# A change to a kernel

A Trainium2 kernel in raw Bass. Each change is traced through the code before it is run; then its result is given, and at the end why.

## The inputs

The reference program's inputs, by name, type and shape:

~~~text
L0_attn_hidden_states: float32 [8, 512, 128]
L0_attn_W_in: float32 [128, 256]
L0_attn_W_xproj: float32 [128, 40]
L0_attn_W_dt: float32 [8, 128]
L0_attn_b_dt: float32 [128]
L0_attn_A_log: float32 [128, 16]
L0_attn_D: float32 [128]
L0_attn_W_out: float32 [256, 128]
L0_attn_K_x: float32 [128, 1, 4]
L0_attn_b_x: float32 [128]
L0_attn_K_z: float32 [128, 1, 4]
L0_attn_b_z: float32 [128]
L0_ffn_router_w: float32 [16, 128]
L0_ffn_bias: float32 [16]
L0_ffn_gate_w: float32 [16, 128, 128]
L0_ffn_up_w: float32 [16, 128, 128]
L0_ffn_down_w: float32 [16, 128, 128]
L0_ffn_sh_gate_w: float32 [128, 256]
L0_ffn_sh_up_w: float32 [128, 256]
L0_ffn_sh_down_w: float32 [256, 128]
~~~

## The kernel

This version passes the check below. Parts that the changes do not touch are left out, as marked.

~~~python
import numpy as np
import concourse.bass as bass
from concourse import mybir
from contextlib import ExitStack
FP32 = mybir.dt.float32
F32R = mybir.dt.float32r
BF16 = mybir.dt.bfloat16
ALU = mybir.AluOpType
ACT = mybir.ActivationFunctionType
AX = mybir.AxisListType
P = 128
D = 128
BATCH, SEQ = 8, 512
TT = SEQ // P
E, NSH = 16, 2
NE = E + NSH
GROUPS, TOP_EXPERTS, TOP_GROUPS = 4, 4, 2
EPG = E // GROUPS
ROUTE_SCALE = 2.5
NS, RANK, TAPS = 16, 8, 4
EPS = 1e-5
LAG = 3
PARTS = 3
PAIRS = NS // 2
# ... lines 25 to 27 left out
LN_STEPS = 2 * TT + 1
def run(pieces):
    for _ in pieces:
        pass
class Steps:
    def __init__(self, eng, sem, base):
        self.eng, self.sem, self.base, self.n = eng, sem, base, 0
    def do(self, ins):
        ins.then_inc(self.sem, 1)
        self.n += 1
    def settle(self):
        self.eng.wait_ge(self.sem, self.base + self.n)
    def settle_apart(self):
        self.settle()
        self.eng.sem_inc(self.sem, 1)
        self.n += 1
def program(nc, x_in, w_in, w_xproj, w_dt, b_dt, a_log, d_skip, w_out, k_x, b_x, k_z, b_z,
            router_w, route_bias, gate_w, up_w, down_w, sh_gate_w, sh_up_w, sh_down_w, out):
    ctx = ExitStack()
    with ctx:
        def sb(name, shape, dt=FP32):
            return ctx.enter_context(nc.sbuf_tensor(name, shape, dt))
        def sem(name):
            return ctx.enter_context(nc.semaphore(name))
        x_sb = sb("x_sb", [P, BATCH + 3, TT, D])
        ident = sb("ident", [P, P])
        ident_bf = sb("ident_bf", [P, P], BF16)
        w_hi = sb("w_hi", [P, NE, 3, P], F32R)
        w_lo = sb("w_lo", [P, NE, 3, P], F32R)
        stage = sb("stage", [P, NE, 3, P])
        xn = sb("xn", [P, TT, D])
        stats = sb("stats", [P, TT, 6])
        mean_var = sb("mean_var", [P, TT, 2])
        var_eps = sb("var_eps", [P, TT])
        rstd = sb("rstd", [P, TT])
        minus_half = sb("minus_half", [P, TT])
        bank = [ctx.enter_context(nc.psum_tensor(f"bank{n}", [P, 2, SEQ], FP32)) for n in range(4)]
        router_sb = sb("router_sb", [P, E])
        bias_sb = sb("bias_sb", [P, TT, E])
        sel_e = sb("sel_e", [P, E, P], BF16)
        before = sb("before", [P, GROUPS, GROUPS])
        same_tile = sb("same_tile", [P, TT, E])
        xt = sb("xt", [P, SEQ])
        sg = sb("sg", [P, 2, SEQ])
        act = sb("act", [P, 2, SEQ])
        act_hi = sb("act_hi", [P, 3, SEQ], F32R)
        act_lo = sb("act_lo", [P, 3, SEQ], F32R)
        out_t = sb("out_t", [P, SEQ])
        c_t = sb("c_t", [P, SEQ], BF16)
        c_parts = sb("c_parts", [P, TT, P], BF16)
        th = sb("th", [P, TT, E])
        score = sb("score", [P, TT, E])
        biased = sb("biased", [P, TT, E])
        pair_sum = sb("pair_sum", [P, TT * GROUPS, 6])
        g_score = sb("g_score", [P, TT, GROUPS])
        g_ge = sb("g_ge", [P, TT, GROUPS, GROUPS])
        g_gt = sb("g_gt", [P, TT, GROUPS, GROUPS])
        g_rank = sb("g_rank", [P, TT * GROUPS])
# ... lines 86 to 96 left out
        w_in_sb = sb("w_in_sb", [P, 2, P])
        taps_row = sb("taps_row", [P, 2, P, TAPS])
        w_tap = sb("w_tap", [P, 2, TAPS, P])
        w_xp = sb("w_xp", [P, RANK + 2 * NS])
        w_xp_t = sb("w_xp_t", [RANK, P])
        w_dt_sb = sb("w_dt_sb", [RANK, P])
# ... lines 103 to 106 left out
        b_dt_sb = sb("b_dt_sb", [P, 1])
        d_sb = sb("d_sb", [P, 1])
        a_log_sb = sb("a_log_sb", [P, NS])
        a_neg = sb("a_neg", [P, NS])
        log_consts = sb("log_consts", [P, 2 * len(LOG1P)])
        sel_n = sb("sel_n", [P, 2 * NS, P], BF16)
        x_pad = sb("x_pad", [P, SEQ + TAPS - 1])
        u = [sb(f"u{n}", [P, SEQ]) for n in range(2)]
        z = [sb(f"z{n}", [P, SEQ]) for n in range(2)]
        delta = [sb(f"delta{n}", [P, SEQ]) for n in range(2)]
        du = [sb(f"du{n}", [P, SEQ]) for n in range(2)]
        bc_parts = [sb(f"bc_parts{n}", [P, SEQ], BF16) for n in range(2)]
        y_sb = sb("y_sb", [P, SEQ])
        setup = Setup(nc, ctx, dict(locals()))
        moe_phase(nc, ctx, "f1", dict(locals()), setup, None)
        mamba_phase(nc, ctx, dict(locals()), setup)
        moe_phase(nc, ctx, "f2", dict(locals()), None, out)
class Setup:
    CHUNKS = [(0, NSH)] + [(NSH + n, NSH + n + 4) for n in range(0, E, 4)]
    def __init__(self, nc, ctx, m):
        self.nc, self.m = nc, m
        def sem(name):
            return ctx.enter_context(nc.semaphore(name))
        self.x_first, self.x_rest = sem("x_first"), sem("x_rest")
        self.router_loaded, self.small_loaded = sem("router_loaded"), sem("small_loaded")
        self.experts_loaded = [sem(f"experts_loaded{n}") for n in range(len(self.CHUNKS))]
        self.idents, self.halves, self.selects = sem("idents"), sem("halves"), sem("selects")
        self.zeroed = sem("zeroed")
        self.hi_done, self.lo_done, self.taps_done = sem("hi_done"), sem("lo_done"), sem("taps_done")
        self.xp_pe, self.xp_act, self.a_step = sem("xp_pe"), sem("xp_act"), sem("a_step")
    def load(self, sp):
        m = self.m
        x_sb, stage, x_in = m["x_sb"], m["stage"], m["x_in"]
        sp.dma_start(x_sb[:, 1], x_in[0].rearrange("(t p) d -> p t d", p=P)).then_inc(self.x_first, 16)
        sp.dma_start(m["router_sb"][:, :], m["router_w"]).then_inc(self.router_loaded, 16)
        sp.dma_start(m["bias_sb"][:, :, :],
                     m["route_bias"].partition_broadcast(P).unsqueeze(1).broadcast_to([P, TT, E])
                     ).then_inc(self.router_loaded, 16)
        for (a, b), done in zip(self.CHUNKS, self.experts_loaded):
            if a == 0:
                srcs = (m["sh_gate_w"].rearrange("d (q f) -> d q f", q=NSH),
                        m["sh_up_w"].rearrange("d (q f) -> d q f", q=NSH),
                        m["sh_down_w"].rearrange("(q f) d -> f q d", q=NSH))
            else:
                srcs = [m[n][a - NSH:b - NSH].rearrange("e r c -> r e c") for n in ("gate_w", "up_w", "down_w")]
            for n, src in enumerate(srcs):
                sp.dma_start(stage[:, a:b, n, :], src).then_inc(done, 16)
        sp.dma_start(x_sb[:, 2:BATCH + 1], x_in[1:BATCH].rearrange("b (t p) d -> p b t d", p=P)
                     ).then_inc(self.x_rest, 16)
        small = [(m["w_in_sb"][:, :, :], m["w_in"].rearrange("d (h c) -> d h c", h=2)),
                 (m["taps_row"][:, 0].rearrange("p c k -> p (c k)"), m["k_x"].partition_broadcast(P)),
                 (m["taps_row"][:, 1].rearrange("p c k -> p (c k)"), m["k_z"].partition_broadcast(P)),
                 (m["w_xp"][:, :], m["w_xproj"]), (m["w_dt_sb"][:, :], m["w_dt"]),
                 (m["w_out_sb"][:, :, :], m["w_out"].rearrange("(h c) d -> c h d", h=2)),
                 (m["b_x_sb"][:, :], m["b_x"]), (m["b_z_sb"][:, :], m["b_z"]), (m["b_dt_sb"][:, :], m["b_dt"]),
                 (m["d_sb"][:, :], m["d_skip"]), (m["a_log_sb"][:, :], m["a_log"])]
        for dst, src in small:
            sp.dma_start(dst, src).then_inc(self.small_loaded, 16)
        self.small = 16 * len(small)
    def wait_small(self, eng):
        eng.wait_ge(self.small_loaded, self.small)
    def pool_first(self, pool):
        nc, m = self.nc, self.m
        for v in (m["ident"], m["ident_bf"]):
            nc.gpsimd.memset(v[:], 0.0).then_inc(self.idents, 1)
        nc.gpsimd.memset(m["before"][:], 1.0).then_inc(self.idents, 1)
        nc.gpsimd.memset(m["minus_half"][:], -0.5).then_inc(self.halves, 1)
        pool.wait_ge(self.idents, 3)
        for v in (m["ident"], m["ident_bf"]):
            nc.gpsimd.affine_select(out=v[:], in_=v[:], compare_op=ALU.not_equal, fill=1.0, base=0,
                                    pattern=[[-1, P]], channel_multiplier=1).then_inc(self.idents, 1)
        nc.gpsimd.affine_select(out=m["before"][:], in_=m["before"][:], compare_op=ALU.is_gt, fill=0.0, base=0,
                                pattern=[[1, GROUPS], [-1, GROUPS]], channel_multiplier=0).then_inc(self.idents, 1)
        pool.wait_ge(self.halves, 1)
    def pool_second(self, pool):
        nc, m = self.nc, self.m
        steps = Steps(pool, self.selects, 0)
        for v, rows in ((m["sel_e"], E), (m["sel_n"], 2 * NS)):
            steps.do(nc.gpsimd.memset(v[:], 0.0))
            for part in range(PARTS):
                steps.settle()
                steps.do(nc.gpsimd.affine_select(out=v[:], in_=v[:], compare_op=ALU.not_equal, fill=1.0,
                                                 base=-part * rows, pattern=[[-1, rows], [0, P]],
                                                 channel_multiplier=1))
        self.wait_small(pool)
        for h in range(2):
            for k in range(TAPS):
                nc.gpsimd.tensor_tensor(m["w_tap"][:, h, k, :], m["w_in_sb"][:, h, :], m["taps_row"][:, h, :, k],
                                        ALU.mult).then_inc(self.taps_done, 1)
    def act_high_parts(self, ae):
        for (a, b), done in zip(self.CHUNKS, self.experts_loaded):
            ae.wait_ge(done, 48)
            self.nc.scalar.activation(self.m["w_hi"][:, a:b], self.m["stage"][:, a:b], ACT.Copy
                                      ).then_inc(self.hi_done, 1)
    def dve_low_parts(self, dve):
        for n, (a, b) in enumerate(self.CHUNKS):
            dve.wait_ge(self.hi_done, n + 1)
            flat = lambda v: v[:, a:b].rearrange("p e n c -> p (e n c)")
            self.nc.vector.tensor_tensor(flat(self.m["w_lo"]), flat(self.m["stage"]),
                                         flat(self.m["w_hi"]).bitcast(FP32), ALU.subtract).then_inc(self.lo_done, 1)
    def dve_zeros(self, dve):
        nc, m = self.nc, self.m
        zero = Steps(dve, self.zeroed, 0)
        for v in (m["x_sb"][:, 0], m["x_sb"][:, BATCH + 1:], m["c_parts"][:], m["act_hi"][:].bitcast(FP32),
                  m["act_lo"][:].bitcast(FP32), m["x_pad"][:, 0:1], m["x_pad"][:, SEQ + 1:SEQ + TAPS - 1],
                  m["bc_parts"][0][:], m["bc_parts"][1][:], m["u"][1][:], m["z"][1][:], m["y_sb"][:]):
            zero.do(nc.vector.memset(v, 0.0))
        zero.do(nc.vector.memset(m["same_tile"][:], 1.0))
        for n, (a, b) in enumerate(LOG1P):
            if n == len(LOG1P) - 1:
                b *= LOG1P_SCALE
            zero.do(nc.vector.memset(m["log_consts"][:, 2 * n:2 * n + 1], a))
            zero.do(nc.vector.memset(m["log_consts"][:, 2 * n + 1:2 * n + 2], b))
        zero.settle()
        zero.do(nc.vector.memset(m["same_tile"][:, :, 0:1], 0.0))
        zero.settle()
    def pe_delta_weight(self, pe, bank):
        nc, m = self.nc, self.m
        self.wait_small(pe)
        nc.tensor.transpose(bank[0:RANK, 0, 0:P], m["w_xp"][:, 0:RANK], m["ident"][:, :]).then_inc(self.xp_pe, 1)
        pe.wait_ge(self.xp_act, 1)
        nc.tensor.matmul(bank[:, 1, 0:P], m["w_xp_t"][:, :], m["w_dt_sb"][:, :], start=True,
                         stop=True).then_inc(self.xp_pe, 1)
    def act_delta_weight(self, ae, bank):
        nc, m = self.nc, self.m
        ae.wait_ge(self.xp_pe, 1)
        nc.scalar.activation(m["w_xp_t"][:, :], bank[0:RANK, 0, 0:P], ACT.Copy).then_inc(self.xp_act, 1)
        ae.wait_ge(self.xp_pe, 2)
        nc.scalar.activation(m["w_delta"][:, :], bank[:, 1, 0:P], ACT.Copy).then_inc(self.xp_act, 1)
    def act_decay_rates(self, ae):
        nc, m = self.nc, self.m
        nc.scalar.activation(m["a_neg"][:, :], m["a_log_sb"][:, :], ACT.Exp).then_inc(self.a_step, 1)
        ae.wait_ge(self.a_step, 1)
        nc.scalar.mul(m["a_neg"][:, :], m["a_neg"][:, :], -1.0).then_inc(self.a_step, 1)
        ae.wait_ge(self.a_step, 2)
def norm_stats(nc, steps, x_sb, slot, stats, mean_var, var_eps, ready):
    for t in range(TT):
        steps.do(nc.vector.bn_stats(stats[:, t, :], x_sb[:, slot, t, :]))
    yield
    steps.settle_apart()
    for t in range(TT):
        steps.do(nc.vector.bn_aggr(mean_var[:, t, :], stats[:, t, :]))
    steps.settle()
    nc.vector.tensor_scalar(var_eps[:, :], mean_var[:, :, 1], EPS, None, ALU.add).then_inc(ready, 1)
    yield
def norm_apply(nc, x_sb, slot, xn, mean_var, rstd, done):
    for t in range(TT):
        nc.vector.tensor_scalar(xn[:, t, :], x_sb[:, slot, t, :], mean_var[:, t, 0:1], rstd[:, t:t + 1],
                                ALU.subtract, ALU.mult).then_inc(done, 1)
def moe_phase(nc, ctx, tag, m, setup, out):
    (x_sb, ident, ident_bf, w_hi, w_lo, xn, stats, mean_var, var_eps, rstd, minus_half, bank, router_sb,
     bias_sb, sel_e, before, same_tile, xt, sg, act, act_hi, act_lo, out_t, c_t, c_parts, th,
     score, biased, pair_sum, g_score, g_ge, g_gt, g_rank, g_in, masked, top8, above, tied, n_above, tie_at,
     picked, total, comb, rest) = (m[n] for n in (
         "x_sb ident ident_bf w_hi w_lo xn stats mean_var var_eps rstd minus_half bank router_sb bias_sb "
         "sel_e before same_tile xt sg act act_hi act_lo out_t c_t c_parts th score biased "
         "pair_sum g_score g_ge g_gt g_rank g_in masked top8 above tied n_above tie_at picked total comb "
         "rest").split())
# ... lines 265 to 267 left out
    def sem(name):
        return ctx.enter_context(nc.semaphore(f"{tag}_{name}"))
# ... lines 270 to 283 left out
    ROUTE_STEPS = 34
    with (nc.sbuf_tensor(f"{tag}_x_hi", [P, 2, SEQ], F32R) as x_hi,
          nc.sbuf_tensor(f"{tag}_x_lo", [P, 2, SEQ], F32R) as x_lo, nc.Block() as block):
        @block.sync
        def _(sp):
            if setup:
                setup.load(sp)
            if out is not None:
                rows = out.rearrange("b (t p) d -> b p t d", p=P)
                with sp.Fori(0, BATCH) as i:
                    sp.wait_ge(x_added, i + 2)
                    sp.dma_start(rows[i], x_sb[:, i + 1]).then_inc(stored, 16)
                sp.wait_ge(stored, 16 * BATCH)
        @block.gpsimd
        def _(pool):
            def norm_root(r):
                pool.wait_ge(var_ready, r + 1)
                nc.gpsimd.tensor_tensor(rstd[:, :], var_eps[:, :], minus_half[:, :], ALU.pow).then_inc(rstd_ready, 1)
            if setup:
                setup.pool_first(pool)
            norm_root(0)
            if setup:
                setup.pool_second(pool)
            with pool.Fori(0, BATCH // 2) as turn:
                for q in range(2):
                    i = turn * 2 + q
                    for k in range(NE):
                        if k == 3:
                            norm_root(i + 1)
                        g = i * NE + k
                        pool.wait_ge(hi_ready, g + 1)
                        nc.gpsimd.tensor_tensor(act_lo[:, k % 3], act[:, k % 2], act_hi[:, k % 3].bitcast(FP32),
                                                ALU.subtract).then_inc(lo_ready, 1)
        @block.scalar
        def _(ae):
            nc.scalar.preload_act_table_set("silu_and_others")
            def copy_xt(r):
                ae.wait_ge(xt_ready, r + 1)
                nc.scalar.activation(xt[:, :], misc, ACT.Copy).then_inc(xt_copied, 1)
            def tanh(r):
                ae.wait_ge(logits_ready, r + 1)
                nc.scalar.activation(th[:].rearrange("p t e -> p (t e)"), misc[:, 0:TT * E], ACT.Tanh,
                                     scale=0.5).then_inc(tanh_ready, 1)
            def read_acc(i):
                nc.scalar.activation(out_t[:, :], acc, ACT.Copy, scale=0.5).then_inc(acc_read, 1)
            copy_xt(0)
            tanh(0)
            if setup:
                setup.act_high_parts(ae)
            with ae.Fori(0, BATCH // 2) as turn:
                for q in range(2):
                    i = turn * 2 + q
                    for k in range(NE):
                        g = i * NE + k
                        if k == 1:
                            ae.wait_ge(ct_ready, i + 1)
                            nc.scalar.activation(c_t[:, :], misc_bf[:, 0:SEQ], ACT.Copy).then_inc(ct_copied, 1)
                        ae.wait_ge(h_ready, g + 1)
                        ae.wait_ge(act_ready, g + 1)
                        nc.scalar.activation(sg[:, k % 2], h_bank[:, k % 2], ACT.Silu).then_inc(sg_ready, 1)
                        for j in ([k - 1] if k else []) + ([k] if k == NE - 1 else []):
                            ae.wait_ge(act_ready, i * NE + j + 3)
                            ae.wait_ge(down_done, i * NE + j + LAG - 1)
                            nc.scalar.activation(act_hi[:, j % 3], act[:, j % 2], ACT.Copy).then_inc(hi_ready, 1)
                        if k == LAG - 1:
                            ae.wait_ge(down_done, i * NE + LAG + 1)
                            read_acc(i)
                        if k == 6:
# ... lines 352 to 355 left out
            if setup:
                setup.act_delta_weight(ae, c_bank)
            ae.wait_ge(down_done, BATCH * NE + LAG + 1)
            ae.wait_ge(ot_ready, BATCH)
            read_acc(BATCH)
        @block.vector
        def _(dve):
            dve.sem_inc(sg_ready, 2)
            dve.sem_inc(w_done, 2)
            dve.sem_inc(act_ready, 2)
            dve.sem_inc(lo_ready, LAG)
            dve.sem_inc(down_done, 1)
            def stats_of(r, slot):
                steps = Steps(dve, norm_step, r * LN_STEPS)
                return norm_stats(nc, steps, x_sb, slot, stats, mean_var, var_eps, var_ready)
            def apply_to(r, slot):
                dve.wait_ge(rstd_ready, r + 1)
                norm_apply(nc, x_sb, slot, xn, mean_var, rstd, xn_ready)
            def route(r, first=False):
                s = Steps(dve, route_step, r * ROUTE_STEPS)
                flat = lambda a: a[:].rearrange("p t e -> p (t e)")
                grouped = lambda a: a[:].rearrange("p t (g e) -> p (t g) e", g=GROUPS)
                gs = g_score[:].rearrange("p t g -> p (t g)")
                dve.wait_ge(tanh_ready, r + 1)
                s.do(nc.vector.tensor_scalar(flat(score), flat(th), 0.5, 0.5, ALU.mult, ALU.add))
                s.settle()
                s.do(nc.vector.tensor_tensor(flat(biased), flat(score), flat(bias_sb), ALU.add))
                s.settle()
                yield
# ... lines 385 to 420 left out
                yield
                fourth = top8[:, :, TOP_EXPERTS - 1:TOP_EXPERTS].broadcast_to([P, TT, E])
                s.do(nc.vector.tensor_tensor(above[:], masked[:], fourth, ALU.is_gt))
                s.do(nc.vector.tensor_tensor(tied[:], masked[:], fourth, ALU.is_equal))
                s.settle()
                s.do(nc.vector.tensor_reduce(n_above[:], above[:], AX.X, ALU.add))
                s.do(nc.vector.tensor_tensor_scan(flat(tie_at), flat(same_tile), flat(tied), 0.0,
                                                  ALU.mult, ALU.add))
                s.settle()
                s.do(nc.vector.tensor_tensor(tie_at[:], tie_at[:],
                                             n_above[:].unsqueeze(2).broadcast_to([P, TT, E]), ALU.add))
                s.settle()
                s.do(nc.vector.scalar_tensor_tensor(flat(picked), flat(tie_at), float(TOP_EXPERTS), flat(tied),
                                                    ALU.is_le, ALU.mult))
                s.settle()
# ... lines 436 to 447 left out
                s.do(nc.vector.scalar_tensor_tensor(comb[:], picked[:], ROUTE_SCALE,
                                                    total[:].unsqueeze(2).broadcast_to([P, TT, E]),
                                                    ALU.mult, ALU.mult))
                s.settle()
                yield
                if not first:
                    dve.wait_ge(ct_ready, r)
                s.do(nc.vector.tensor_copy(c_parts[:, :, 0:E], comb[:]))
                s.settle()
                s.do(nc.vector.tensor_tensor(rest[:], comb[:], c_parts[:, :, 0:E], ALU.subtract))
                s.settle()
                s.do(nc.vector.tensor_copy(c_parts[:, :, E:2 * E], rest[:]))
                s.settle()
                nc.vector.tensor_tensor(c_parts[:, :, 2 * E:3 * E], rest[:], c_parts[:, :, E:2 * E],
                                        ALU.subtract).then_inc(parts_ready, 1)
                assert s.n == ROUTE_STEPS, s.n
                yield
            def split_x(r, q):
                dve.wait_ge(xt_copied, r + 1)
                nc.vector.tensor_copy(x_hi[:, q], xt[:, :]).then_inc(x_split, 1)
                yield
                dve.wait_ge(x_split, 2 * r + 1)
                nc.vector.tensor_tensor(x_lo[:, q], xt[:, :], x_hi[:, q].bitcast(FP32),
                                        ALU.subtract).then_inc(x_split, 1)
                yield
            def add_rows(i):
                dve.wait_ge(ot_ready, i + 1)
                nc.vector.tensor_tensor(x_sb[:, i], x_sb[:, i], misc.rearrange("p (t d) -> p t d", t=TT),
                                        ALU.add).then_inc(x_added, 1)
            if setup:
                dve.wait_ge(setup.x_first, 16)
            run(stats_of(0, 1))
            if setup:
                setup.dve_zeros(dve)
            apply_to(0, 1)
            if setup:
                dve.wait_ge(setup.router_loaded, 32)
                dve.wait_ge(setup.idents, 6)
            run(split_x(0, 0))
            run(route(0, first=True))
            if setup:
                setup.dve_low_parts(dve)
                dve.wait_ge(setup.x_rest, 16)
            with dve.Fori(0, BATCH // 2) as turn:
                for q in range(2):
                    i = turn * 2 + q
                    norming, routing, splitting = stats_of(i + 1, i + 2), route(i + 1), split_x(i + 1, 1 - q)
                    for k in range(NE):
                        g = i * NE + k
                        dve.wait_ge(sg_ready, g + 3)
                        if k >= NSH:
                            r = i * E + (k - NSH)
                            dve.wait_ge(cb_ready, r + 1)
                            nc.vector.tensor_tensor(sg[:, k % 2], sg[:, k % 2], c_bank[:, k % 2],
                                                    ALU.mult).then_inc(w_done, 1)
                        dve.wait_ge(u_ready, g + 1)
                        if k >= NSH:
                            dve.wait_ge(w_done, r + 3)
                        dve.wait_ge(lo_ready, g + LAG - 1)
                        nc.vector.tensor_tensor(act[:, k % 2], sg[:, k % 2], u_bank[:, k % 2],
                                                ALU.mult).then_inc(act_ready, 1)
                        if k in (1, 2):
                            next(norming)
                        if k == 4:
                            dve.wait_ge(xt_ready, i + 1)
                            apply_to(i + 1, i + 2)
                        if k == 5:
                            add_rows(i)
# ... lines 516 to 519 left out
                        if 9 <= k <= 16:
                            next(routing)
            add_rows(BATCH)
            dve.wait_ge(x_added, BATCH + 1)
        @block.tensor
        def _(pe):
            def transpose_xn(r):
                pe.wait_ge(xn_ready, TT * (r + 1))
                for t in range(TT):
                    last = nc.tensor.transpose(misc[:, t * P:(t + 1) * P], xn[:, t, :], ident[:, :])
                last.then_inc(xt_ready, 1)
            def logits(r):
                pe.wait_ge(xt_copied, r + 1)
                for t in range(TT):
                    last = nc.tensor.matmul(misc[:, t * E:(t + 1) * E], xt[:, t * P:(t + 1) * P],
                                            router_sb[:, :], start=True, stop=True)
                last.then_inc(logits_ready, 1)
            def transpose_parts(r):
                pe.wait_ge(tanh_ready, r + 1)
                pe.wait_ge(parts_ready, r + 1)
                for t in range(TT):
                    last = nc.tensor.transpose(misc_bf[:, t * P:(t + 1) * P], c_parts[:, t, :], ident_bf[:, :])
                last.then_inc(ct_ready, 1)
            def down(i, k):
                j = k % NE
                pe.wait_ge(lo_ready, i * NE + k + 1 + LAG)
                if k == 0:
                    pe.wait_ge(acc_read, i + 1)
                dt = w_hi[:, j, 2, :], w_lo[:, j, 2, :]
                first, last = j == 0, j == NE - 1
                nc.tensor.matmul(acc, dt[0], act_hi[:, j % 3], start=first, stop=False, skip_group_check=True)
                nc.tensor.matmul(acc, dt[1], act_hi[:, j % 3], start=False, stop=False, skip_group_check=True)
                nc.tensor.matmul(acc, dt[0], act_lo[:, j % 3], start=False, stop=last,
                                 skip_group_check=True).then_inc(down_done, 1)
            def transpose_out(i):
                pe.wait_ge(acc_read, i + 1)
                for t in range(TT):
                    last = nc.tensor.transpose(misc[:, t * P:(t + 1) * P], out_t[:, t * P:(t + 1) * P], ident[:, :])
                last.then_inc(ot_ready, 1)
            def product(dst, n, k, q, new_row=None):
                if new_row is not None:
                    pe.wait_ge(x_split, 2 * new_row + 1)
                nc.tensor.matmul(dst, w_hi[:, k, n, :], x_hi[:, q], start=True, stop=False)
                nc.tensor.matmul(dst, w_lo[:, k, n, :], x_hi[:, q], start=False, stop=False)
                if new_row is not None:
                    pe.wait_ge(x_split, 2 * new_row + 2)
                return nc.tensor.matmul(dst, w_hi[:, k, n, :], x_lo[:, q], start=False, stop=True)
            if setup:
                pe.wait_ge(setup.idents, 6)
            transpose_xn(0)
            if setup:
                pe.wait_ge(setup.router_loaded, 32)
            logits(0)
            if setup:
                pe.wait_ge(setup.zeroed, 1)
                pe.wait_ge(setup.lo_done, len(setup.CHUNKS))
                pe.wait_ge(setup.selects, 8)
            nc.tensor.matmul(acc, w_hi[:, 0, 2, :], act_hi[:, 1], start=True, stop=True)
            with pe.Fori(0, BATCH // 2) as turn:
                for q in range(2):
                    i = turn * 2 + q
                    for k in range(NE):
                        g = i * NE + k
                        pe.wait_ge(sg_ready, g + 1)
                        product(h_bank[:, k % 2], 0, k, q, i if k == 0 else None).then_inc(h_ready, 1)
                        if k < LAG:
                            down(i, k - LAG)
                        pe.wait_ge(act_ready, g + 1)
                        product(u_bank[:, k % 2], 1, k, q).then_inc(u_ready, 1)
                        if k == 0:
                            transpose_parts(i)
                        if k >= NSH:
                            r = i * E + (k - NSH)
                            pe.wait_ge(ct_copied, i + 1)
                            pe.wait_ge(w_done, r + 1)
                            nc.tensor.matmul(c_bank[:, k % 2], sel_e[:, k - NSH, :], c_t[:, :], start=True,
                                             stop=True).then_inc(cb_ready, 1)
                        if k >= LAG:
                            down(i, k - LAG)
                        if k == 4:
                            pe.wait_ge(ct_copied, i + 1)
                            transpose_out(i)
# ... lines 602 to 606 left out
            if setup:
                pe.wait_ge(w_done, BATCH * E + 2)
                setup.pe_delta_weight(pe, c_bank)
            for k in range(-LAG, 0):
                down(BATCH, k)
            transpose_out(BATCH)
def mamba_phase(nc, ctx, m, setup):
    (x_sb, ident, xn, stats, mean_var, var_eps, rstd, minus_half, bank, w_tap, w_xp, w_delta, w_out_sb,
     b_x_sb, b_z_sb, b_dt_sb, d_sb, a_neg, log_consts, sel_n, x_pad, u, z, delta, du, bc_parts, y_sb, stage) = (
        m[n] for n in (
            "x_sb ident xn stats mean_var var_eps rstd minus_half bank w_tap w_xp w_delta w_out_sb b_x_sb "
            "b_z_sb b_dt_sb d_sb a_neg log_consts sel_n x_pad u z delta du bc_parts y_sb stage").split())
    b_bank, c_bank = bank[0], bank[1]
    y_acc, misc = bank[2][:, 0, :], bank[2][:, 1, :]
    front = bank[3]
    room = stage[:].rearrange("p a b c -> p (a b c)")
    at = [0]
    def place(*shape):
        n = int(np.prod(shape))
        at[0] += n
        v = room[:, at[0] - n:at[0]]
        return v.rearrange("p (a s l) -> p a s l", a=shape[0], s=shape[1]) if len(shape) == 3 else (
            v.rearrange("p (s l) -> p s l", s=shape[0]) if len(shape) == 2 else v)
    decay = place(2, 2, SEQ)
    state_in = place(2, SEQ), m["taps_row"][:].rearrange("p h c k -> p (h c k)").rearrange(
# ... lines 632 to 635 left out
    rest, second = m["xt"][:, :], m["c_t"][:, :]
    assert at[0] <= NE * 3 * P
    def sem(name):
        return ctx.enter_context(nc.semaphore(f"mb_{name}"))
# ... lines 640 to 653 left out
    y_ready, zeroed = sem("y_ready"), sem("zeroed")
    pair_added = sem("pair_added")
    ACT_SOFT, POOL_SOFT = 11, 5
    SOFT_PIECES = (0, 0, 0, 1, 2, 2, 1, 0)
    with nc.sbuf_tensor("states", [P, 2, 2, SEQ], FP32) as states, nc.Block() as block:
        @block.gpsimd
        def _(pool):
            def norm_root(r):
                pool.wait_ge(var_ready, r + 1)
                nc.gpsimd.tensor_tensor(rstd[:, :], var_eps[:, :], minus_half[:, :], ALU.pow).then_inc(rstd_ready, 1)
            def soft(r, q):
                count = Steps(pool, soft_pool, r * POOL_SOFT)
                pool.wait_ge(soft_act, (r + 1) * ACT_SOFT)
                product = soft_e
                for factor in soft_factors:
# ... lines 669 to 675 left out
                count.settle()
                nc.gpsimd.tensor_tensor(du[q][:, :], delta[q][:, :], u[q][:, :], ALU.mult).then_inc(du_ready, 1)
                yield
            norm_root(0)
            norm_root(1)
            run(soft(0, 0))
            with pool.Fori(0, BATCH // 2) as turn:
                for q in range(2):
                    i = turn * 2 + q
                    softening = soft(i + 1, 1 - q)
                    for n in range(PAIRS):
                        pool.wait_ge(mul_done, i * PAIRS + n + 3)
                        both = state_c[:, n % 2]
                        nc.gpsimd.tensor_tensor(both[:, 0], both[:, 0], both[:, 1], ALU.add).then_inc(pair_added, 1)
                        if n == 3:
                            norm_root(i + 2)
# ... lines 692 to 694 left out
        def _(ae):
            def copy_xt(r):
                ae.wait_ge(xt_ready, r + 1)
                nc.scalar.activation(x_pad[:, 1:SEQ + 1], misc, ACT.Copy).then_inc(xt_copied, 1)
            def gelu(r, h, dst, bias):
                ae.wait_ge(conv_ready, 2 * r + 1 + h)
                nc.scalar.activation(dst[:, :], front[:, h, :], ACT.Gelu, bias=bias[:, 0:1]).then_inc(gated, 1)
                nc.scalar.preload_act_table_set("exp_and_others")
            def parts(r, q):
                ae.wait_ge(bc_ready, r + 1)
                nc.scalar.activation(bc_parts[q][0:2 * NS, :], front[0:2 * NS, 0, :], ACT.Copy).then_inc(first_part, 1)
                yield
                ae.wait_ge(rest_ready, r + 1)
                nc.scalar.activation(second[0:2 * NS, :], rest[0:2 * NS, :], ACT.Copy).then_inc(second_part, 1)
                yield
                nc.scalar.activation(bc_parts[q][2 * NS:4 * NS, :], rest[0:2 * NS, :], ACT.Copy).then_inc(parts_ready, 1)
                yield
            def soft(r):
# ... lines 713 to 730 left out
            def decays(i, n, q):
                ae.wait_ge(scan_done, i * PAIRS + n + 1)
                if n == 0:
                    ae.wait_ge(soft_pool, (i + 1) * POOL_SOFT)
                for s in range(2):
                    nc.scalar.activation(decay[:, n % 2, s, 1:SEQ], delta[q][:, 1:SEQ], ACT.Exp,
                                         scale=a_neg[:, 2 * n + s:2 * n + s + 1]).then_inc(decay_ready, 1)
# ... lines 738 to 743 left out
            copy_xt(1)
            ae.wait_ge(zeroed, 3)
            decays(0, 0, 0)
            with ae.Fori(0, BATCH // 2) as turn:
# ... lines 748 to 771 left out
        def _(dve):
            def stats_of(r, slot):
                steps = Steps(dve, norm_step, r * LN_STEPS)
                return norm_stats(nc, steps, x_sb, slot, stats, mean_var, var_eps, var_ready)
            def apply_to(r, slot):
                dve.wait_ge(rstd_ready, r + 1)
                norm_apply(nc, x_sb, slot, xn, mean_var, rstd, xn_ready)
            def parts(r, q):
                dve.wait_ge(first_part, r + 1)
                nc.vector.tensor_tensor(rest[0:2 * NS, :], front[0:2 * NS, 0, :], bc_parts[q][0:2 * NS, :],
                                        ALU.subtract).then_inc(rest_ready, 1)
                yield
                dve.wait_ge(second_part, r + 1)
                nc.vector.tensor_tensor(bc_parts[q][4 * NS:6 * NS, :], rest[0:2 * NS, :], second[0:2 * NS, :],
                                        ALU.subtract).then_inc(parts_ready, 1)
                yield
            dve.sem_inc(scan_done, 2)
# ... lines 789 to 791 left out
            for v in (decay[:, 0, :, 0:1], decay[:, 1, :, 0:1], state_c[:, 1, 0]):
                nc.vector.memset(v, 0.0).then_inc(zeroed, 1)
            run(stats_of(0, 1))
            apply_to(0, 1)
# ... lines 796 to 799 left out
            def input_of(g, n, q):
                dve.wait_ge(b_ready, g + 1)
                dve.wait_ge(scan_done, g + 1)
                nc.vector.tensor_tensor(state_in[n % 2], du[q][:, :].unsqueeze(1).broadcast_to([P, 2, SEQ]),
                                        b_bank[:], ALU.mult).then_inc(in_done, 1)
            def finish_y(i, q):
                dve.wait_ge(sum_done, i * PAIRS + 2)
                dve.wait_ge(out_ready, i + 1)
                nc.vector.scalar_tensor_tensor(y_sb[:, :], u[q][:, :], d_sb[:, 0:1], y_acc,
                                               ALU.mult, ALU.add).then_inc(y_ready, 1)
# ... lines 810 to 847 left out
            finish_y(BATCH, 1)
            dve.wait_ge(out_ready, BATCH + 2)
            nc.vector.tensor_tensor(x_sb[:, BATCH], x_sb[:, BATCH], misc.rearrange("p (t d) -> p t d", t=TT),
                                    ALU.add).then_inc(x_added, 1)
            dve.wait_ge(x_added, BATCH + 2)
        @block.tensor
        def _(pe):
            def transpose_xn(r):
                pe.wait_ge(x_added, r)
                pe.wait_ge(xn_ready, TT * (r + 1))
                for t in range(TT):
                    last = nc.tensor.transpose(misc[:, t * P:(t + 1) * P], xn[:, t, :], ident[:, :])
                last.then_inc(xt_ready, 1)
            def conv(r, h, taps):
                pe.wait_ge(xt_copied, r + 1)
                for k in taps:
                    last = nc.tensor.matmul(front[:, h, :], w_tap[:, h, k, :], x_pad[:, k:k + SEQ],
                                            start=(k == 0), stop=(k == TAPS - 1))
                if TAPS - 1 in taps:
                    last.then_inc(conv_ready, 1)
            def project_bc(r, q):
                pe.wait_ge(gated, 2 * r + 1)
                nc.tensor.matmul(front[0:2 * NS, 0, :], w_xp[:, RANK:], u[q][:, :], start=True,
                                 stop=True).then_inc(bc_ready, 1)
            def project_delta(r, q):
                nc.tensor.matmul(front[:, 1, :], w_delta[:, :], u[q][:, :], start=True,
                                 stop=True).then_inc(dt_ready, 1)
            def spread(dst, i, n, q, c):
                for s in range(2):
                    last = nc.tensor.matmul(dst[:, s, :], sel_n[:, c * NS + 2 * n + s, :], bc_parts[q][:, :],
                                            start=True, stop=True)
                return last
            def add_states(g, n):
                pe.wait_ge(pair_added, g + 2)
                nc.tensor.matmul(y_acc, ident[:, :], state_c[:, n % 2, 0, :], start=(n == 0),
                                 stop=(n == PAIRS - 1), skip_group_check=True).then_inc(sum_done, 1)
            def project_out(i, q, tiles):
                pe.wait_ge(y_ready, i + 1)
                for t in tiles:
                    cols = slice(t * P, (t + 1) * P)
                    nc.tensor.matmul(misc[:, cols], y_sb[:, cols], w_out_sb[:, 0, :], start=True, stop=False)
                    last = nc.tensor.matmul(misc[:, cols], z[1 - q][:, cols], w_out_sb[:, 1, :], start=False,
                                            stop=True)
                if TT - 1 in tiles:
                    last.then_inc(out_ready, 1)
            setup.wait_small(pe)
            pe.wait_ge(setup.taps_done, 2 * TAPS)
            transpose_xn(0)
            conv(0, 0, range(TAPS))
# ... lines 897 to 902 left out
            spread(b_bank, 0, 0, 0, 0).then_inc(b_ready, 1)
            pe.wait_ge(zeroed, 3)
            nc.tensor.matmul(y_acc, ident[:, :], state_c[:, 1, 0, :], start=True, stop=False, skip_group_check=True)
            with pe.Fori(0, BATCH // 2) as turn:
# ... lines 907 to 936 left out
            add_states(BATCH * PAIRS - 1, PAIRS - 1)
            pe.wait_ge(xt_copied, BATCH + 2)
            project_out(BATCH, 0, range(TT))
_INS = ["L0_attn_hidden_states", "L0_attn_W_in", "L0_attn_W_xproj", "L0_attn_W_dt", "L0_attn_b_dt",
# ... lines 941 to 943 left out
_COLUMNS = {"L0_attn_b_dt", "L0_attn_D", "L0_attn_b_x", "L0_attn_b_z"}
def kernel(**inputs):
# ... lines 946 to 949 left out
    for name in _INS:
# ... lines 951 to 953 left out
        elif name in ("L0_attn_K_x", "L0_attn_K_z"):
# ... lines 955 to 959 left out
        args.append(nc.dram_tensor(f"in_{name}", a.shape, mybir.dt.from_np(a.dtype), kind="ExternalInput").ap())
    args.append(nc.dram_tensor("out_0", (BATCH, SEQ, D), FP32, kind="ExternalOutput").ap())
# ... lines 962 to 965 left out
~~~

## The check

Each version is built for the chip and then run in the instruction-level simulator with its race detector on. The run must end, and the outputs must be finite and agree with the reference within bounds. A version can fail by a data race, a semaphore race, a deadlock, NaN or inf, wrong values, a read of memory that it has not written, or a refusal by the build. The simulator fills memory that was never written with NaN and refuses most reads of bytes that still belong to an earlier tile.

## Change 1, to the kernel above

~~~diff
--- before.py
+++ after.py
@@ -64,6 +64,8 @@
         bank = [ctx.enter_context(nc.psum_tensor(f"bank{n}", [P, 2, SEQ], FP32)) for n in range(4)]
         router_sb = sb("router_sb", [P, E])
         bias_sb = sb("bias_sb", [P, TT, E])
+        sel_e_row = sb("sel_e_row", [P, E], BF16)
+        sel_n_row = sb("sel_n_row", [P, 2 * NS], BF16)
         sel_e = sb("sel_e", [P, E, P], BF16)
         before = sb("before", [P, GROUPS, GROUPS])
         same_tile = sb("same_tile", [P, TT, E])
@@ -122,7 +124,9 @@
         mamba_phase(nc, ctx, dict(locals()), setup)
         moe_phase(nc, ctx, "f2", dict(locals()), None, out)
 class Setup:
-    CHUNKS = [(0, NSH)] + [(NSH + n, NSH + n + 4) for n in range(0, E, 4)]
+    CHUNKS = [(0, NSH), (NE - LAG, NE), (NSH, 6), (6, 10), (10, NE - LAG)]
+    DVE_CHUNKS = 3
+    SELECTS = 2 * (1 + PARTS)
     def __init__(self, nc, ctx, m):
         self.nc, self.m = nc, m
         def sem(name):
@@ -131,7 +135,8 @@
         self.router_loaded, self.small_loaded = sem("router_loaded"), sem("small_loaded")
         self.experts_loaded = [sem(f"experts_loaded{n}") for n in range(len(self.CHUNKS))]
         self.idents, self.halves, self.selects = sem("idents"), sem("halves"), sem("selects")
-        self.zeroed = sem("zeroed")
+        self.zeroed, self.consts = sem("zeroed"), sem("consts")
+        self.sel_e_done, self.sel_n_done, self.lo_pool = sem("sel_e_done"), sem("sel_n_done"), sem("lo_pool")
         self.hi_done, self.lo_done, self.taps_done = sem("hi_done"), sem("lo_done"), sem("taps_done")
         self.xp_pe, self.xp_act, self.a_step = sem("xp_pe"), sem("xp_act"), sem("a_step")
     def load(self, sp):
@@ -178,38 +183,65 @@
         nc.gpsimd.affine_select(out=m["before"][:], in_=m["before"][:], compare_op=ALU.is_gt, fill=0.0, base=0,
                                 pattern=[[1, GROUPS], [-1, GROUPS]], channel_multiplier=0).then_inc(self.idents, 1)
         pool.wait_ge(self.halves, 1)
+    def pool_zeros(self, pool):
+        nc, m = self.nc, self.m
+        for v in (m["act_hi"][:].bitcast(FP32), m["act_lo"][:].bitcast(FP32)):
+            nc.gpsimd.memset(v, 0.0).then_inc(self.zeroed, 1)
     def pool_second(self, pool):
         nc, m = self.nc, self.m
         steps = Steps(pool, self.selects, 0)
-        for v, rows in ((m["sel_e"], E), (m["sel_n"], 2 * NS)):
+        for v in (m["sel_e_row"], m["sel_n_row"]):
             steps.do(nc.gpsimd.memset(v[:], 0.0))
-            for part in range(PARTS):
-                steps.settle()
+        for part in range(PARTS):
+            steps.settle()
+            for v, rows in ((m["sel_e_row"], E), (m["sel_n_row"], 2 * NS)):
                 steps.do(nc.gpsimd.affine_select(out=v[:], in_=v[:], compare_op=ALU.not_equal, fill=1.0,
-                                                 base=-part * rows, pattern=[[-1, rows], [0, P]],
-                                                 channel_multiplier=1))
+                                                 base=-part * rows, pattern=[[-1, rows]], channel_multiplier=1))
+        steps.settle()
+        assert steps.n == self.SELECTS
+        nc.gpsimd.tensor_copy(m["sel_n"][:], m["sel_n_row"][:].unsqueeze(2).broadcast_to([P, 2 * NS, P])
+                              ).then_inc(self.sel_n_done, 1)
+        for v in (m["x_pad"][:, 0:1], m["x_pad"][:, SEQ + 1:SEQ + TAPS - 1], m["bc_parts"][0][:],
+                  m["bc_parts"][1][:], m["u"][1][:], m["z"][1][:], m["y_sb"][:]):
+            nc.gpsimd.memset(v, 0.0).then_inc(self.sel_n_done, 1)
+        for n in range(self.DVE_CHUNKS, len(self.CHUNKS)):
+            self.low_part(nc.gpsimd, pool, n, self.lo_pool)
         self.wait_small(pool)
         for h in range(2):
             for k in range(TAPS):
                 nc.gpsimd.tensor_tensor(m["w_tap"][:, h, k, :], m["w_in_sb"][:, h, :], m["taps_row"][:, h, :, k],
                                         ALU.mult).then_inc(self.taps_done, 1)
-    def act_high_parts(self, ae):
-        for (a, b), done in zip(self.CHUNKS, self.experts_loaded):
-            ae.wait_ge(done, 48)
+    def act_high_parts(self, ae, chunks):
+        for n in chunks:
+            a, b = self.CHUNKS[n]
+            ae.wait_ge(self.experts_loaded[n], 48)
             self.nc.scalar.activation(self.m["w_hi"][:, a:b], self.m["stage"][:, a:b], ACT.Copy
                                       ).then_inc(self.hi_done, 1)
-    def dve_low_parts(self, dve):
-        for n, (a, b) in enumerate(self.CHUNKS):
-            dve.wait_ge(self.hi_done, n + 1)
-            flat = lambda v: v[:, a:b].rearrange("p e n c -> p (e n c)")
-            self.nc.vector.tensor_tensor(flat(self.m["w_lo"]), flat(self.m["stage"]),
-                                         flat(self.m["w_hi"]).bitcast(FP32), ALU.subtract).then_inc(self.lo_done, 1)
+    def act_selector(self, ae):
+        ae.wait_ge(self.selects, self.SELECTS)
+        self.nc.scalar.activation(self.m["sel_e"][:], self.m["sel_e_row"][:].unsqueeze(2).broadcast_to([P, E, P]),
+                                  ACT.Copy).then_inc(self.sel_e_done, 1)
+    def low_part(self, engine, queue, n, done):
+        a, b = self.CHUNKS[n]
+        flat = lambda v: v[:, a:b].rearrange("p e n c -> p (e n c)")
+        queue.wait_ge(self.hi_done, n + 1)
+        engine.tensor_tensor(flat(self.m["w_lo"]), flat(self.m["stage"]),
+                             flat(self.m["w_hi"]).bitcast(FP32), ALU.subtract).then_inc(done, 1)
+    def dve_low_parts(self, dve, chunks):
+        for n in chunks:
+            self.low_part(self.nc.vector, dve, n, self.lo_done)
+    def pe_wait_parts(self, pe, k):
+        for n, (a, _) in enumerate(self.CHUNKS):
+            if n == 1:
+                a = 0
+            if k == a and n < self.DVE_CHUNKS:
+                pe.wait_ge(self.lo_done, n + 1)
+            elif k == a:
+                pe.wait_ge(self.lo_pool, n + 1 - self.DVE_CHUNKS)
     def dve_zeros(self, dve):
         nc, m = self.nc, self.m
-        zero = Steps(dve, self.zeroed, 0)
-        for v in (m["x_sb"][:, 0], m["x_sb"][:, BATCH + 1:], m["c_parts"][:], m["act_hi"][:].bitcast(FP32),
-                  m["act_lo"][:].bitcast(FP32), m["x_pad"][:, 0:1], m["x_pad"][:, SEQ + 1:SEQ + TAPS - 1],
-                  m["bc_parts"][0][:], m["bc_parts"][1][:], m["u"][1][:], m["z"][1][:], m["y_sb"][:]):
+        zero = Steps(dve, self.consts, 0)
+        for v in (m["x_sb"][:, 0], m["x_sb"][:, BATCH + 1:], m["c_parts"][:]):
             zero.do(nc.vector.memset(v, 0.0))
         zero.do(nc.vector.memset(m["same_tile"][:], 1.0))
         for n, (a, b) in enumerate(LOG1P):
@@ -301,6 +333,7 @@
                 nc.gpsimd.tensor_tensor(rstd[:, :], var_eps[:, :], minus_half[:, :], ALU.pow).then_inc(rstd_ready, 1)
             if setup:
                 setup.pool_first(pool)
+                setup.pool_zeros(pool)
             norm_root(0)
             if setup:
                 setup.pool_second(pool)
@@ -327,9 +360,13 @@
             def read_acc(i):
                 nc.scalar.activation(out_t[:, :], acc, ACT.Copy, scale=0.5).then_inc(acc_read, 1)
             copy_xt(0)
+            if setup:
+                setup.act_high_parts(ae, [0])
             tanh(0)
             if setup:
-                setup.act_high_parts(ae)
+                setup.act_high_parts(ae, [1])
+                setup.act_selector(ae)
+                setup.act_high_parts(ae, [2, 3, 4])
             with ae.Fori(0, BATCH // 2) as turn:
                 for q in range(2):
                     i = turn * 2 + q
@@ -477,16 +514,17 @@
             if setup:
                 dve.wait_ge(setup.x_first, 16)
             run(stats_of(0, 1))
+            apply_to(0, 1)
             if setup:
                 setup.dve_zeros(dve)
-            apply_to(0, 1)
-            if setup:
                 dve.wait_ge(setup.router_loaded, 32)
                 dve.wait_ge(setup.idents, 6)
             run(split_x(0, 0))
+            if setup:
+                setup.dve_low_parts(dve, [0])
             run(route(0, first=True))
             if setup:
-                setup.dve_low_parts(dve)
+                setup.dve_low_parts(dve, range(1, setup.DVE_CHUNKS))
                 dve.wait_ge(setup.x_rest, 16)
             with dve.Fori(0, BATCH // 2) as turn:
                 for q in range(2):
@@ -571,15 +609,17 @@
                 pe.wait_ge(setup.router_loaded, 32)
             logits(0)
             if setup:
-                pe.wait_ge(setup.zeroed, 1)
-                pe.wait_ge(setup.lo_done, len(setup.CHUNKS))
-                pe.wait_ge(setup.selects, 8)
+                pe.wait_ge(setup.zeroed, 2)
+                pe.wait_ge(setup.hi_done, 1)
+                pe.wait_ge(setup.sel_e_done, 1)
             nc.tensor.matmul(acc, w_hi[:, 0, 2, :], act_hi[:, 1], start=True, stop=True)
             with pe.Fori(0, BATCH // 2) as turn:
                 for q in range(2):
                     i = turn * 2 + q
                     for k in range(NE):
                         g = i * NE + k
+                        if setup:
+                            setup.pe_wait_parts(pe, k)
                         pe.wait_ge(sg_ready, g + 1)
                         product(h_bank[:, k % 2], 0, k, q, i if k == 0 else None).then_inc(h_ready, 1)
                         if k < LAG:
~~~

### Trace

1. Hunks in order.
- H1: SBUF `sel_e_row` [P,16] and `sel_n_row` [P,32], BF16.
- H2: `CHUNKS` becomes (0,2), (15,18), (2,6), (6,10), (10,15). `DVE_CHUNKS` is 3, `SELECTS` is 8.
- H3: semaphores `consts`, `sel_e_done`, `sel_n_done`, `lo_pool`.
- H4: `pool_zeros` clears `act_hi`/`act_lo` on Pool. Selector rows are built on Pool, then widened by Pool (`sel_n`) and ACT (`sel_e`). Pool clears the mamba buffers and makes `w_lo` chunks 3 and 4. `pe_wait_parts` is new, and DVE zeros shrink and count on `consts`.
- H5: Pool calls `pool_zeros` before `norm_root(0)`.
- H6: ACT interleaves high parts, tanh and the selector.
- H7: DVE runs `apply_to(0, 1)` before zeros and low chunk 0 before `route`.
- H8: PE start waits are replaced, and per-k waits are added in the loop.

2. H1 and the row build. The rows take 32 + 64 bytes before padding, so the space sum is skipped. `Setup(nc, ctx, dict(locals()))` comes after both names, so `m` holds them. Steps: two memsets give n=2; part 0 settles at 2 and reaches 4; part 1 settles at 4 and reaches 6; part 2 settles at 6 and reaches 8; the last settle waits 8. The assert holds. Each affine_select rewrites a row that earlier Pool work wrote, and a settle stands between. With base -16*part, the value is p - 16*part - e, so column e gets 1 at partitions e, 16+e and 32+e, matching the c_parts layout. For `sel_n_row` the stride is 32. Values equal the old ones.

3. Widening. ACT waits `selects` at 8, then copies `sel_e_row[:].unsqueeze(2).broadcast_to([P, E, P])`; Pool copies `sel_n_row` to [P,32,128] after its settle. Both are SBUF to SBUF, and the zero step lies in a free dimension, not dim 0. Legal.

4. H2 with the loads. `a == 0` still picks the shared weights for chunk 0. The others slice experts 13:16, 0:4, 4:8 and 8:13, which with the shared pair covers 0..17 once. Each chunk has three DMAs on its own semaphore, so 48 means all landed. ACT takes [0], [1], [2,3,4], so `hi_done` reaches n+1 exactly with chunk n; `queue.wait_ge(self.hi_done, n + 1)` matches.

5. Does PE read any weight before its wait? At k=0, n=0 gives `lo_done >= 1`, and n=1, with a forced to 0, gives `lo_done >= 2`. At k=2 it is `lo_done >= 3`; at k=6 `lo_pool >= 1`; at k=10 `lo_pool >= 2`. The early `down(i, k - LAG)` uses j = -3 % 18 = 15, then 16 and 17: chunk 1, made ready at k=0. Products at k=0,1 use chunk 0; 2..5 chunk 2; 6..9 chunk 3; 10..14 chunk 4; 15..17 chunk 1. `down` at k=3 uses j=0, and at k=17 j=14. Every low part waited for its high part, so `w_hi` is covered too. Later turns repeat waits already met. In f2 `setup` is None and the waits vanish.

6. The early matmul `nc.tensor.matmul(acc, w_hi[:, 0, 2, :], act_hi[:, 1], ...)` needs chunk 0 high (`hi_done >= 1`) and the zeros (`zeroed >= 2`, exactly the two Pool memsets). It used to follow `lo_done >= 5`, hence ACT's tanh read of `misc`. Can it now collide with that read? The bank lines for `acc` and `misc` are left out, but `sel_e_done` comes from ACT behind `tanh(0)`, and the Trainium skill's PSUM page calls the ScalarE queue strict FIFO. Tanh is therefore past. Closed.

7. Zeroed act buffers. The first ACT write to `act_hi[:, 0]` waits `down_done >= 2`; DVE supplies 1, and PE supplies the rest only after `zeroed >= 2`. Pool's first `act_lo` write waits `hi_ready >= 1`, which lies behind that ACT write. `down(0, -3)` reads slot 0 zeros with `lo_ready >= 1`, met by DVE's `sem_inc(lo_ready, LAG)`. Ordered.

8. Is there a cycle in the opening? DVE stats release `norm_root(0)`; Pool is before it only in `pool_first` and `pool_zeros`, neither of which waits on another engine. `rstd_ready` frees `apply_to`, then PE transposes, then ACT `copy_xt(0)`. ACT high part 0 waits only for DMA. PE logits wait router and `xt_copied`; tanh follows. DVE's low part 0 waits `hi_done >= 1`, before tanh on ACT. ACT's selector waits for Pool rows, which need nothing from ACT. Pool low chunk 3 waits `hi_done >= 4`, after the selector. No cycle. DVE chunk 2 waits `hi_done >= 3`; then the loops start. PE at k=6 needs Pool's chunk 3, which precedes Pool's loop and depends on no PE loop work.

9. H7 order. `apply_to(0, 1)` reads `mean_var` (settled before `var_eps`) and `rstd`; it shares nothing with the clears of `x_sb[:, 0]`, `x_sb[:, 9:]` and `c_parts`. `dve_zeros` settles on `consts` with its own count, twice, before `route` reads `same_tile` or writes `c_parts`. PE's removed wait on DVE zeros is replaced by `parts_ready` and `lo_done`, both later on DVE than the settle.

10. `sel_n_done` gets 8 increments and no wait: the diff adds none, and unchanged lines cannot name it. Do mamba readers of `sel_n`, `bc_parts`, `u[1]`, `z[1]`, `y_sb` and `x_pad` race with Pool? Pool later issues two low parts (`lo_pool`), eight `w_tap` products (`taps_done`) and every `act_lo`. PE waits `lo_pool >= 2` in f1 and `taps_done` at `2 * TAPS` before any mamba read. The GPSIMD page warns that consecutive Pool instructions are no barrier between cores. However, it also says each core starts N+1 only after finishing its share of N, and a writing instruction completes when its writes have drained on all eight cores. A completed later `taps_done` therefore implies that the earlier memsets and copy have finished on every core. The page's stale case is a Pool read of another core's partitions; the readers of what Pool wrote here are PE and DVE behind a semaphore.

11. Other engines on those bytes: ACT `copy_xt` waits `xt_ready`, from PE after its taps wait; gelu waits `conv_ready`; ACT `parts` waits `bc_ready`; `finish_y` waits `sum_done` and `out_ready`. All descend from PE's wait. Some mamba opening lines are left out, so this rests on the printed ones.

12. Pool low parts read `stage` and write `w_lo` (F32R): all SBUF, with the same subtract form Pool uses for `act_lo`. Flat sizes are 1536 and 1920 elements, equal on all three operands. Mamba reuses `stage`, but DVE gets there only after f1's `u_ready` waits, behind PE's `lo_pool >= 2`. `taps_row` reads precede the taps increments as before.

13. Weighing. No wrong value, cycle or uncovered weight was found. The riskiest new access is PE's mamba read of `sel_n` and `bc_parts`, whose own semaphore is never awaited; `pe.wait_ge(setup.taps_done, 2 * TAPS)` closes it through Pool's in-order completion. Should an order be missing there, a data race would be the failure. The forecast is a pass.

Verdict before the run: it passes the check (chance of passing: 75 in 100).

### Result

The version passed the check.

## Why change 1 passed

A near version read memory that it had not written, or went out of bounds:

~~~text
RuntimeError: Attempt to read data for sbuf tensor w_hi (id: 9) accessed memory that's uninitialized
~~~

From that version to this one:

~~~diff
--- before.py
+++ after.py
@@ -125,5 +125,5 @@
         moe_phase(nc, ctx, "f2", dict(locals()), None, out)
 class Setup:
-    CHUNKS = [(0, NSH)] + [(NSH + n, NSH + n + 4) for n in range(0, E, 4)]
+    CHUNKS = [(0, NSH), (NE - LAG, NE), (NSH, 6), (6, 10), (10, NE - LAG)]
     DVE_CHUNKS = 3
     SELECTS = 2 * (1 + PARTS)
@@ -233,4 +233,6 @@
     def pe_wait_parts(self, pe, k):
         for n, (a, _) in enumerate(self.CHUNKS):
+            if n == 1:
+                a = 0
             if k == a and n < self.DVE_CHUNKS:
                 pe.wait_ge(self.lo_done, n + 1)
~~~

The likeliest break was PE reading weights before they exist, because the single wait `pe.wait_ge(setup.lo_done, len(setup.CHUNKS))` gave way to per-k waits. The first loop trip reads more than expert 0: with `LAG` 3, `down(i, k - LAG)` at k=0, 1, 2 has k-LAG = -3, -2, -1, and `j = k % NE` gives 15, 16, 17. Those matmuls read `w_hi[:, j, 2, :]` and `w_lo[:, j, 2, :]` while `act_hi` and `act_lo` hold zeros.

Two edits keep this right. `CHUNKS` puts `(NE - LAG, NE)`, experts 15 to 17, second, so ACT and DVE make it early. `if n == 1:` / `a = 0` makes PE wait for `lo_done` 2 at k=0, before the first `down`.

The near version lacks both. Its chunks run in expert order, so the one that holds 15 is `(14, 18)`, awaited only at k=14. At k=0 only `lo_done` 1 is awaited, which covers experts 0 and 1. Its message names an uninitialized read of `w_hi`; likely this is `down(0, -3)` reading expert 15. The rule comes from the code and the check: each weight's first read must be ordered after its writer, here by a wait that covers the writer directly or through another engine, even where the other operand is zero.

The trace in hindsight. The forecast was right. Step 5 decided it: it computed j = 15, 16, 17 for the early downs and tied them to chunk 1's wait at k=0. Step 13 ranked the mamba reads behind `sel_n_done` as riskiest, whereas the near version's fault lay at step 5's place. The pass settles the doubt that step 13 raises about step 10, for the detector only: the mamba reads were accepted as ordered after the earlier clears and copy; the chip is not run. Steps 6 and 11 rested partly on left-out lines, as they said.

To carry over. When one wait for all weights is split into waits per loop index, evaluate every index the loop body forms on its first trips, including negative lags wrapped by a modulus, and match each to the chunk already awaited.
